# A change to a kernel

A Trainium2 kernel in raw Bass. Each change is traced through the code before it is run; then its result is given, and at the end why.

## The inputs

From the reference program:

~~~python
kernel_name = 'mk_metaformer_d2_conv_nchw96_r2_c54151'
~~~

The reference program's inputs, by name, type and shape:

~~~text
x: float32 [16, 48, 64, 64]
L0_conv_dw_w: float32 [4, 48, 1, 3, 3]
L0_conv_dw_b: float32 [4, 48]
L0_conv_pw_w: float32 [4, 48, 48, 1, 1]
L0_conv_pw_b: float32 [4, 48]
L0_conv_router_w: float32 [4, 48]
L0_conv_router_b: float32 [4]
L0_ffn_W1: float32 [192, 48]
L0_ffn_b1: float32 [192]
L0_ffn_W2: float32 [48, 192]
L0_ffn_b2: float32 [48]
L1_conv_ln_w: float32 [48]
L1_conv_ln_b: float32 [48]
L1_conv_in_w: float32 [4, 192, 48]
L1_conv_conv_w: float32 [4, 96, 4]
L1_conv_conv_b: float32 [4, 96]
L1_conv_xp_w: float32 [4, 38, 96]
L1_conv_dt_w: float32 [4, 96, 6]
L1_conv_dt_b: float32 [4, 96]
L1_conv_A_log: float32 [4, 96, 16]
L1_conv_Dp: float32 [4, 96]
L1_conv_out_w: float32 [4, 48, 96]
L1_ffn_W1: float32 [192, 48]
L1_ffn_b1: float32 [192]
L1_ffn_W2: float32 [48, 192]
L1_ffn_b2: float32 [48]
~~~

## The kernel

This version passes the check below. Parts that the changes do not touch are left out, as marked.

~~~python
from contextlib import ExitStack
import numpy as np
import concourse.bass as bass
from concourse import mybir
F32 = mybir.dt.float32
F16 = mybir.dt.float16
F8 = mybir.dt.float8e5
ALU = mybir.AluOpType
ACT = mybir.ActivationFunctionType
AXX = mybir.AxisListType.X
B, C, H, W = 16, 48, 64, 64
R = 2 * C
PX = H * W
PAIRS = B // 2
CH = 512
NCH = PX // CH
# ... lines 17 to 22 stand in the diff
GB = 4
NG = GRP // GB
ST = GRP * 2
QH = H // 2
L = QH * QH
DI = 2 * C
NS = 16
KC = 4
PADL = KC - 1
DG = 128 // NS
G = DI // DG
BLK = 32
ROWG = 128 // BLK
GPB = BLK // DG
QUADS = 4
UNITS = 2 * QUADS
TRIO = 3
# ... lines 40 to 59 left out
LN_DEPTH = 2
WIN = (ROWS + 2) * HP
ARENA = 30300
WS = KC + 3
HALF = 64
SM = TAPS + 2
def program(nc, a):
# ... lines 67 to 69 left out
    def sem(name):
        return ctx.enter_context(nc.semaphore(name))
    with ctx:
        ident = sb("ident", [128, 128])
        turn_by = sb("turn_by", [R, R + 2])
        centre = turn_by[:, 0:R]
        of_image = sb("of_image", [R, 2])
        average = sb("average", [R, R])
# ... lines 78 to 86 left out
        router_b = sb("router_b", [R, E])
        rank = sb("rank", [R, E])
        eps = sb("eps", [128, 3])
        w1 = sb("w1", [R, 2, 3, 128], F8)
        w2 = sb("w2", [128, 2, 3, R], F8)
        b1q = sb("b1q", [128, 2, 2], F8)
        b2q = sb("b2q", [R, 2], F8)
        b1 = sb("b1", [128, 2, 2])
        b2 = sb("b2", [R, 2])
        ln_wb = sb("ln_wb", [R, 2])
        a_all = sb("a_all", [128, QUADS, G])
        small_all = sb("small_all", [DI, QUADS, WS])
        w_dbc = sb("w_dbc", [DI, QUADS, DI + 2 * NS])
        xp_rep = sb("xp_rep", [DI, 2, 128])
        w_in = sb("w_in", [R, QUADS, 3, DI])
        wo = sb("wo", [DI, QUADS, HALF])
        dskip = sb("dskip", [DI, QUADS, DI])
# ... lines 104 to 108 left out
        sel_small = sb("sel_small", [R, SM])
# ... lines 110 to 119 left out
        arena = sb("arena", [128, ARENA])
        top = [0]
        def cut(rows, n, dt=F32, at=None):
            if at is None:
                at = top[0]
                top[0] += n
            v = arena[0:rows, at:at + n]
            return v if dt == F32 else v.bitcast(dt)
        padded = cut(R, HP * HP).rearrange("p (h w) -> p h w", h=HP)
        pix = cut(128, GRP * R).rearrange("p (g r) -> p g r", g=GRP)
        pix2 = cut(128, GRP * R).rearrange("p (g r) -> p g r", g=GRP)
        turned = cut(128, GRP * (R + 2)).rearrange("p (g r) -> p g r", g=GRP)
        sq = cut(R, LN_DEPTH * CH).rearrange("p (b n) -> p b n", b=LN_DEPTH)
        lnv = cut(R, LN_DEPTH * CH).rearrange("p (b n) -> p b n", b=LN_DEPTH)
        rstd = cut(R, LN_DEPTH * CH).rearrange("p (b n) -> p b n", b=LN_DEPTH)
# ... lines 135 to 140 stand in the diff
        h8 = cut(128, 2 * 3 * CH // 4, F8).rearrange("p (b n) -> p b n", b=2)
# ... lines 142 to 148 stand in the diff
        b2f = cut(R, 2)
        xp_dt = cut(6, QUADS * DI).rearrange("p (q d) -> p q d", q=QUADS)
        dt_w = cut(6, QUADS * DI).rearrange("p (q d) -> p q d", q=QUADS)
        a_log = cut(128, QUADS * G).rearrange("p (q g) -> p q g", q=QUADS)
# ... lines 153 to 158 stand in the diff
        xi = two_of(cut(DI, 2 * L))
        sz = two_of(cut(DI, 2 * L))
        yz = two_of(cut(DI, 2 * L))
        bmat = two_of(cut(128, 2 * L))
# ... lines 163 to 170 left out
        gel = cut(R, CH)
        assert top[0] <= ARENA, top[0]
        win = x[:, 0:2 * WIN].rearrange("p (i h w) -> p i h w", i=2, w=HP)
        xr = x[:, 2 * WIN:2 * WIN + 2 * CH].rearrange("p (i n) -> p i n", i=2)
        pwb = x[:, 2 * WIN + 2 * CH:2 * WIN + 3 * CH]
        diag = x[:, PX - TAPS * R:PX].rearrange("p (t m) -> p t m", t=TAPS)
        assert 2 * WIN + 3 * CH <= PX - TAPS * R
        ps = ctx.enter_context(nc.psum_tensor("ps", [128, 8, 512], F32))
# ... lines 179 to 184 stand in the diff
        x_in = sem("x_in")
        out_stored = [sem(f"out_stored{j}") for j in range(NCH)]
        x_spilled = sem("x_spilled")
        x_back = sem("x_back")
# ... lines 189 to 192 left out
        taps_ps = sem("taps_ps")
# ... lines 194 to 203 left out
        dve_chain = sem("dve_chain")
        yb_ready = sem("yb_ready")
        router_lhs = sem("router_lhs")
        logits_ready = sem("logits_ready")
# ... lines 208 to 211 left out
        gelu_ready = sem("gelu_ready")
# ... lines 213 to 253 left out
        h_ready = sem("h_ready")
        pr_ready = sem("pr_ready")
        last_pr = sem("last_pr")
        y_acc = sem("y_acc")
# ... lines 258 to 269 stand in the diff
        ]
        CONST_IN = 16 * len(loads)
        LN_FIRST, LN_PAIR = 3 * NCH, 3 * NCH
        T_IN, C_COL, T_ROW, C_ROW, T_NORM, T_OUT, C_INVH, T_BACK, C_INVW = range(9)
# ... lines 274 to 294 left out
        TR = R + 2
        MID = (H // 2) * W + W // 2
        centre_ps = ps[:, 4, GB * TR:GB * TR + 2]
        logits = ps[0:R, 6, GB * (R + 2):GB * (R + 2) + E]
        D_SUMS, D_MASKED, D_VAR2, D_NORMED2 = 1, 2, 4, 6
        A_SQUARE = 1
# ... lines 301 to 307 stand in the diff
        def image(t):
            return t.rearrange("p (h w) -> p h w", w=W)
        def taps_of(window, k):
            dy, dx = divmod(k, 3)
            return window[:, dy:dy + ROWS, dx:dx + W]
        def stream_parts(first, last):
            if first:
                return ("ffn0",) * NCH + ("norm",) * NCH
            if last:
                return ("ffn1",) * NCH
            return ("ffn1",) * NCH + ("ffn0",) * NCH + ("norm",) * NCH
# ... lines 319 to 321 left out
        def is_ffn(parts, t):
            return 0 <= t < len(parts) and parts[t] != "norm"
# ... lines 324 to 329 left out
        def scan_stage(prep, first, step, conv, last, early=lambda slot, v: None):
            for slot in range(G):
                early(slot, 0)
                prep(slot, 0)
            first()
            for v in range(UNITS):
                for m in range(G):
                    if v + 1 < UNITS:
                        early(m, v + 1)
# ... lines 339 to 342 left out
            last()
# ... lines 344 to 351 left out
            return divmod(n, G)
        def settled(eng):
            eng.nop(nofuse=True)
# ... lines 355 to 363 stand in the diff
                def shifted(v):
                    q, i = divmod(v, 2)
                    if v >= 2:
                        sync.wait_ge(z_ps, 2 * (p * UNITS + v - 1))
                    for h in range(2):
                        sync.dma_start(xs[h * C:(h + 1) * C, i, PADL - h:XSW],
                                       xq[i * C:(i + 1) * C, q * L:q * L + XSW - PADL + h]).then_inc(xs_in[i], 16)
                def spread_delta(v, m):
# ... lines 372 to 374 left out
                    if m == 0:
                        sync.wait_ge(delta_out, (p * UNITS + v + 1) * 16)
                        settled(sync)
# ... lines 378 to 382 left out
                def spread_state(v, k, dst, landed, freed, count):
                    sync.wait_ge(bc_out, bc_count(p, v) * 16)
                    if v >= 2:
                        settled(sync)
                        sync.wait_ge(freed, count)
                    rows = slice(DI + k * NS, DI + (k + 1) * NS)
                    sync.dma_start(dst[:, v % 2, :],
# ... lines 390 to 395 left out
                def load_window(t):
                    i = t % 2
                    if t >= 2:
                        sync.wait_ge(taps_ps, (p + 1) * NCH + t - 1)
                        settled(sync)
                        sync.wait_ge(xm_out[i], 16 * (p * (NCH // 2) + t // 2))
                    sync.dma_start(win[:, i], a["pn"][:, t * ROWS:t * ROWS + ROWS + 2, :]).then_inc(conv_in[i], 16)
                    sync.dma_start(xr[:, i, :], a["x"][p + 1][:, t * CH:(t + 1) * CH]).then_inc(conv_in[i], 16)
                def store_mixed(t):
                    sync.wait_ge(xm_ready, (p + 1) * NCH + t + 1)
                    sync.dma_start(a["xm"][:, t * CH:(t + 1) * CH], xr[:, t % 2, :]).then_inc(xm_out[t % 2], 16)
# ... lines 407 to 425 left out
                if not last:
# ... lines 427 to 429 left out
                    sync.dma_start(a["pn"], padded).then_inc(pn_out, 16)
# ... lines 431 to 433 left out
                settled(sync)
                sync.wait_ge(pix_vec, p * VEC_PAIR + vec_before(T_NORM) + NG // 4)
                if not last:
                    settled(sync)
                    sync.wait_ge(pn_out, (p + 1) * 16)
                shifted(0)
                shifted(1)
                if not last:
# ... lines 442 to 444 left out
                if not last:
                    store_mixed(NCH - 1)
                    for i in range(2):
                        sync.wait_ge(xm_out[i], (p + 1) * 16 * (NCH // 2))
                        settled(sync)
                    sync.dma_start(x[:], a["xsp"]).then_inc(x_back, 16)
                    sync.wait_ge(mo_copied, (p + 1) * 2 * QUADS)
                    sync.dma_start(xin, a["x"][p + 2]).then_inc(x_in, 16)
                    sync.wait_ge(pix_ps, p * PS_PAIR + turned_out(NG - 1))
                    sync.dma_start(col, a["xm"]).then_inc(xm_in, 16)
                for j in range(NCH):
                    sync.wait_ge(ffn_done, p * 2 * NCH + NCH + j + 1)
                    sync.dma_start(a["out"][p][:, j * CH:(j + 1) * CH],
                                   x[:, j * CH:(j + 1) * CH]).then_inc(out_stored[j], 16)
            for p in range(0, PAIRS - 1):
                pair(p, False)
            pair(PAIRS - 1, True)
            for j in range(NCH):
# ... lines 463 to 473 stand in the diff
                pe.wait_ge(ffn_done, P * 2 * NCH + MID // CH + 1)
                pe.matmul(ps[0:R, 4, 0:2], centre, x[:, MID:MID + 2], start=True, stop=True).then_inc(centre_row, 1)
            def turn_in(P, n):
# ... lines 477 to 481 left out
                if n >= 4:
                    pe.wait_ge(pix_act, P * ACT_PAIR + act_before(T_IN) + n - 3)
                    settled(pe)
                    pe.wait_ge(ln_act, P * LN_ACT + A_SQUARE + n - 4)
                    settled(pe)
                if n == 4:
                    pe.wait_ge(centre_ready, P + 1)
                    settled(pe)
                pe.wait_ge(ffn_done, P * 2 * NCH + c + 1)
                for g in range(GB):
                    px = (c * GB + g) * 128
                    mm = pe.matmul(ps[:, 4 + n % 4, g * TR:(g + 1) * TR], x[:, px:px + 128], turn_by[:],
                                   start=True, stop=True)
                mm.then_inc(pix_ps, 1)
# ... lines 496 to 499 left out
            def stream(n0, f0, parts, ready, src, P):
                for t in range(len(parts) + 3):
                    if 0 <= t - 1 < len(parts):
                        j, n = (t - 1) % NCH, n0 + t - 1
                        pe.wait_ge(squared, n + 1)
                        if not (parts[0] == "norm" and t - 1 < LN_DEPTH):
                            pe.wait_ge(logged, n - LN_DEPTH + 1)
                        pe.matmul(ps[0:R, LN_DEPTH + j % LN_DEPTH, :], average[:], sq[:, j % LN_DEPTH, :],
                                  start=True, stop=True).then_inc(averaged, 1)
                    if t < len(parts):
                        j, n = t % NCH, n0 + t
                        ready(t)
                        if not (parts[0] == "norm" and t < LN_DEPTH):
                            pe.wait_ge(normed, n - LN_DEPTH + 1)
                        pe.matmul(ps[0:R, j % LN_DEPTH, :], centre, src[parts[t]][:, j * CH:(j + 1) * CH],
                                  start=True, stop=True).then_inc(centred, 1)
                    if is_ffn(parts, t - 2):
                        j = t - 2
                        layer = int(parts[j] == "ffn1")
                        pe.wait_ge(normed, n0 + j + 1)
                        if j == 0:
                            ready(NCH - 1)
                        if j > 0:
                            pe.wait_ge(hf_ready, f0 + j)
                        settled(pe)
                        for b in range(3):
                            mm = pe.matmul(ps[:, 4 + b, :], w1[:, layer, b, :], xq8[:, j % 2, :],
                                           start=True, stop=True)
                        mm.then_inc(fc1_ready, 1)
                    if is_ffn(parts, t - 3):
                        j = t - 3
                        layer = int(parts[j] == "ffn1")
                        pe.wait_ge(h8_ready, f0 + j + 1)
                        if j > 0:
                            pe.wait_ge(yf_ready, f0 + j)
                        settled(pe)
                        for b in range(3):
                            mm = pe.matmul(ps[0:R, 7, :], w2[:, layer, b, :],
                                           h8[:, j % 2, b * CH:(b + 1) * CH],
                                           start=(b == 0), stop=(b == 2))
                        mm.then_inc(fc2_ready, 1)
                    n = turned_in(parts, t)
                    if n == 0:
                        take_middle(P)
                    if n:
                        turn_in(P, n - 1)
# ... lines 546 to 548 left out
            def turn(src, rows_in, rows_out, ready, chunks=range(NG), banks=range(NG)):
                for c in chunks:
                    ready(c)
                    for g in range(GB):
                        mm = pe.transpose(ps[0:rows_out, banks[c], g * rows_in:(g + 1) * rows_in],
                                          src(c * GB + g), ident[0:rows_in, 0:rows_in])
                    mm.then_inc(pix_ps, 1)
            def transform(src, mat, ready, chunks=range(NG), banks=range(NG)):
                for c in chunks:
                    ready(c)
                    for g in range(GB):
                        mm = pe.matmul(ps[0:R, banks[c], g * 128:(g + 1) * 128], src(c * GB + g), mat[:],
                                       start=True, stop=True)
                    mm.then_inc(pix_ps, 1)
            def first_ready(t):
                if t == 0:
# ... lines 565 to 586 stand in the diff
                              start=True, stop=True).then_inc(pw_ps, 1)
            stream(NCH, 0, stream_parts(True, False), first_ready, {"ffn0": col, "norm": xin}, 0)
            def pair(p, last):
                pe.wait_ge(normed, p * LN_PAIR + LN_FIRST)
                if not last:
# ... lines 592 to 597 left out
                def all_evacuated(stage):
                    def ready(c):
                        if c == 0:
                            pe.wait_ge(pix_act, p * ACT_PAIR + act_before(stage))
                            settled(pe)
# ... lines 603 to 613 left out
                settled(pe)
                pe.wait_ge(pix_vec, p * VEC_PAIR + vec_before(C_INVH))
                settled(pe)
                def project_in(V, q, i, c):
                    for j in range(2):
                        mm = pe.matmul(ps[0:DI, 6 + c, :], w_in[:, q, j, :],
                                       xs[:, i, c * 512 + 2 * j:c * 512 + 2 * j + 512],
                                       start=(j == 0), stop=(j == 1))
                    mm.then_inc(xi_ps, 1)
# ... lines 623 to 633 left out
                def prep_first():
# ... lines 635 to 639 left out
                    for c in range(2):
                        pe.wait_ge(xi_ready, 2 * V + c + 1)
                        of_xi(DI, 6 + c, w_dbc[:, 0, 0:DI], 0, c).then_inc(dt_ready, 1)
# ... lines 643 to 655 left out
                def prep(slot, v):
# ... lines 657 to 673 left out
                    if slot == PE_DBC:
                        for c in range(2):
                            pe.wait_ge(sz_ready, 2 * V + c + 1)
                            of_xi(128, 6 + c, w_dbc[:, q, :], i, c).then_inc(dt_ready, 1)
# ... lines 678 to 702 left out
                def states(v, r):
# ... lines 704 to 708 left out
                    for c in range(2):
                        for b in range(TRIO):
                            mm = pe.matmul(ps[b * BLK:(b + 1) * BLK, c, :], gather[:, r, :],
                                           hs[:, (r * TRIO + b) % HSS, c * 512:(c + 1) * 512],
                                           start=False, stop=(r == GPB - 1), skip_group_check=True)
                    mm.then_inc(y_acc, 1)
                def project(q, c, bank):
                    pe.wait_ge(yz_ready, p * UNITS + 2 * q + 2)
                    for i in range(2):
                        mm = pe.matmul(ps[i * HALF:(i + 1) * HALF, bank, :], wo[:, q, :],
                                       yz[:, i, c * 512:(c + 1) * 512], start=True, stop=True,
                                       skip_group_check=True)
                    mm.then_inc(mo_ready, 1)
# ... lines 722 to 752 left out
                def conv(slot, v):
# ... lines 754 to 760 left out
                    if slot in CONV_TAPS:
# ... lines 762 to 770 left out
                        for k in CONV_TAPS[slot]:
                            mm = pe.matmul(ps[0:R, 7, :], diag[:, k, :], taps_of(win[:, v % 2], k),
                                           start=(k == 0), stop=(k == TAPS - 1), skip_group_check=True)
                        if k == TAPS - 1:
                            mm.then_inc(taps_ps, 1)
                    if slot == PE_PW:
                        pe.wait_ge(gelu_ready, (p + 1) * NCH + v + 1)
# ... lines 778 to 793 left out
                def final():
# ... lines 795 to 797 left out
                    settled(pe)
                    project(QUADS - 1, 0, 6)
                    if not last:
# ... lines 801 to 804 left out
                settled(pe)
# ... lines 806 to 810 left out
                def ready(t):
# ... lines 812 to 815 left out
                    if t == 2 * NCH:
                        pe.wait_ge(x_in, (p + 3) * 16)
                stream(p * LN_PAIR + LN_FIRST, p * 2 * NCH + NCH, stream_parts(False, last), ready,
                       {"ffn1": x, "ffn0": col, "norm": xin}, p + 1)
            for p in range(0, PAIRS - 1):
                pair(p, False)
# ... lines 822 to 832 stand in the diff
                bank = ps[:, 4 + n % 4, 0:GB * TR]
                act.activation(flat(turned)[:, c * GB * TR:(c + 1) * GB * TR], bank, ACT.Copy).then_inc(pix_act, 1)
                act.activation(pix2[:, c * GB:(c + 1) * GB, :],
                               bank.rearrange("p (g r) -> p g r", g=GB)[:, :, 0:R],
                               ACT.Square).then_inc(ln_act, 1)
            def stream(n0, f0, parts, P):
                for t in range(len(parts) + 3):
                    if 0 <= t - 1 < len(parts):
                        k, n = (t - 1) % LN_DEPTH, n0 + t - 1
                        e = int(parts[t - 1] != "norm")
                        old = not (parts[0] == "norm" and t - 1 < LN_DEPTH)
                        act.wait_ge(averaged, n + 1)
                        if old:
                            act.wait_ge(rstd_ready, n - LN_DEPTH + 1)
                        act.activation(lnv[:, k, :], ps[0:R, LN_DEPTH + k, :], ACT.Ln,
                                       bias=eps[0:R, e:e + 1]).then_inc(logged, 1)
                        act.wait_ge(logged, n + 1)
                        if old:
                            act.wait_ge(normed, n - LN_DEPTH + 1)
                        act.activation(rstd[:, k, :], lnv[:, k, :], ACT.Exp, scale=-0.5).then_inc(rstd_ready, 1)
                    if t < len(parts):
                        k, n = t % LN_DEPTH, n0 + t
                        act.wait_ge(centred, n + 1)
                        if not (parts[0] == "norm" and t < LN_DEPTH):
                            act.wait_ge(averaged, n - LN_DEPTH + 1)
                        act.activation(sq[:, k, :], ps[0:R, k, :], ACT.Square).then_inc(squared, 1)
                    if is_ffn(parts, t - 2):
                        j = t - 2
                        act.wait_ge(fc1_ready, f0 + j + 1)
                        if j >= 2:
                            act.wait_ge(hr_ready, 2 * (f0 + j - 1))
                        act.activation(hf[:, j % 2, :], ps[:, 4:7, :].rearrange("p b n -> p (b n)"),
                                       ACT.Copy).then_inc(hf_ready, 1)
                    if turned_in(parts, t):
                        turn_in(P, turned_in(parts, t) - 1)
            def router(count):
                act.wait_ge(logit_max, count)
                act.activation(rt[:, 1, :], rt[:, 0, :], ACT.Exp, bias=rs[:, 0:1]).then_inc(exps_ready, 1)
            def evac(p, stage, dst, rows, cols):
                for c in range(SIZE[stage]):
                    act.wait_ge(pix_ps, p * PS_PAIR + ps_before(stage) + c + 1)
                    act.activation(dst[:, c * cols:(c + 1) * cols], ps[0:rows, c, 0:cols],
                                   ACT.Copy).then_inc(pix_act, 1)
            def evac_turned(p, dst, done, chunks=range(NG), banks=range(NG)):
                turned = dst[:].rearrange("p (v u) -> p u v", u=W)
                for c in chunks:
                    act.wait_ge(pix_ps, p * PS_PAIR + done(c))
                    act.activation(turned[:, 2 * GB * c:2 * GB * (c + 1), :],
# ... lines 881 to 895 stand in the diff
                    act.wait_ge(pw_ps, j + 1)
                    if j >= 2:
                        act.wait_ge(xm_ready, j - 1)
# ... lines 899 to 904 stand in the diff
                act.wait_ge(ln_dve, p * LN_DVE + D_SUMS)
                act.activation(nrm[:, 1, :], nrm[:, 0, :], ACT.Ln, bias=eps[:, 0:1],
                               scale=1.0 / C).then_inc(ln_act, 1)
                act.activation(nrm[:, 3, :], nrm[:, 0, :], ACT.Ln).then_inc(ln_act, 1)
                act.wait_ge(ln_act, l0 + A_LOG_V)
                act.activation(nrm[:, 2, :], nrm[:, 1, :], ACT.Exp, scale=-0.5).then_inc(ln_act, 1)
                act.wait_ge(ln_act, l0 + A_LOG_S)
                act.activation(nrm[:, 4, :], nrm[:, 3, :], ACT.Exp, scale=0.5).then_inc(ln_act, 1)
            def rest(p, last):
# ... lines 914 to 916 left out
                if not last:
# ... lines 918 to 920 left out
                for c in range(NCR):
                    act.wait_ge(pix_ps, p * PS_PAIR + ps_before(C_ROW) + c + 1)
                    part = slice(c * 512, (c + 1) * 512)
                    act.activation(flat(xd[:])[:, part], ps[:, c, :], ACT.Copy).then_inc(pix_act, 1)
                    act.activation(flat(pix)[:, part], ps[:, c, :], ACT.Square).then_inc(ln_act, 1)
                for h in range(2):
                    part = slice(h * (ST // 2), (h + 1) * (ST // 2))
                    act.wait_ge(ln_dve, d0 + D_VAR2 + h)
                    act.activation(st[:, 2, part], st[:, 1, part], ACT.Ln, bias=eps[:, 1:2],
                                   scale=1.0 / C).then_inc(ln_act, 1)
                    act.wait_ge(ln_act, l0 + A_LOG2 + 2 * h)
                    act.activation(st[:, 3, part], st[:, 2, part], ACT.Exp, scale=-0.5).then_inc(ln_act, 1)
# ... lines 933 to 939 left out
                part = lambda t, c: t[:, c * 512:(c + 1) * 512]
                def silu_xi(v):
# ... lines 942 to 945 left out
                    for c in range(2):
                        act.wait_ge(xi_ps, 2 * V + c + 1)
                        act.activation(part(xi[:, i, :], c), ps[0:DI, 6 + c, :], ACT.Silu,
                                       bias=small_all[:, q, KC:KC + 1]).then_inc(xi_ready, 1)
# ... lines 950 to 957 left out
                def softplus(v):
# ... lines 959 to 963 left out
                    for c in range(2):
                        act.wait_ge(dt_ready, 2 * V + c + 1)
                        act.activation(part(delta, c), ps[0:DI, 6 + c, :], ACT.Softplus,
                                       bias=small_all[:, v // 2, KC + 1:KC + 2]).then_inc(delta_ready, 1)
                def first_states(c, bank, made, dst, kept):
                    act.wait_ge(made, 2 * p + c + 1)
                    act.activation(part(dst[:, 0, :], c), ps[:, bank, :], ACT.Copy).then_inc(kept, 1)
# ... lines 971 to 987 left out
                def early(slot, v):
# ... lines 989 to 1024 left out
                def decay(v, m):
# ... lines 1026 to 1029 left out
                    act.activation(da[:, m % DAS, :], dbc[:, m % DBC, :], ACT.Exp,
                                   scale=a_all[:, v // 2, m:m + 1]).then_inc(da_ready, 1)
# ... lines 1032 to 1068 left out
                def gelu(v):
                    act.preload_act_table(ACT.Gelu)
                    act.wait_ge(taps_ps, (p + 1) * NCH + v + 1)
                    if v:
                        act.wait_ge(pw_ps, (p + 1) * NCH + v)
                    act.activation(gel, ps[0:R, 7, :], ACT.Gelu,
                                   bias=sel_small[:, TAPS:TAPS + 1]).then_inc(gelu_ready, 1)
                    exp_table()
                def final():
                    if not last:
# ... lines 1079 to 1081 left out
                scan_stage(prep, first, step, lambda slot, v: None, final, early)
                evac_turned(p, xq, inverted, evens(NG // 2, NG), INV_BANK)
                evac(p, T_BACK, flat(pix), 128, GB * R)
                stream(p * LN_PAIR + LN_FIRST, p * 2 * NCH + NCH, stream_parts(False, last), p + 1)
            roots(0)
            for p in range(0, PAIRS - 2):
                rest(p, False)
                roots(p + 1)
            rest(PAIRS - 2, False)
            roots(PAIRS - 1)
# ... lines 1092 to 1114 stand in the diff
                dve.wait_ge(dve_chain, base[0] + steps[0])
            rows = lambda t: t.rearrange("p g (i c) -> p (g i) c", c=C)
            half = lambda t, h: t[:, h * (GRP // 2):(h + 1) * (GRP // 2), :]
            half_st = lambda k, h: st[:, k, h * (ST // 2):(h + 1) * (ST // 2)]
# ... lines 1119 to 1121 left out
            def point_turn(P):
                dve.wait_ge(centre_row, P + 1)
                dve.tensor_tensor(turn_by[:, R:TR], ps[0:R, 4, 0:1].broadcast_to([R, 2]), of_image[:],
                                  ALU.mult).then_inc(cvec_ready, 1)
# ... lines 1126 to 1130 left out
            def stream(n0, f0, parts, edged, P):
                for t in range(1, len(parts) + 4):
# ... lines 1133 to 1138 left out
                    if is_ffn(parts, t - 1):
# ... lines 1140 to 1144 left out
                        dve.tensor_tensor(xq8[:, j % 2, :], ps[0:R, j % 2, :], rstd[:, j % 2, :],
                                          ALU.mult, saturate=False).then_inc(normed, 1)
                    elif t - 1 < len(parts):
# ... lines 1148 to 1152 left out
                        dve.tensor_tensor(rows, image(ps[0:R, j % LN_DEPTH, :]), image(rstd[:, j % LN_DEPTH, :]),
                                          ALU.mult).then_inc(normed, 1)
# ... lines 1155 to 1158 left out
                    if is_ffn(parts, t - 2):
# ... lines 1160 to 1164 left out
                        dve.tensor_scalar(hr[:, j % 2, 0:2 * CH], hf[:, j % 2, 0:2 * CH],
                                          b1[:, layer, 0:1], 0.0, ALU.add, ALU.max).then_inc(hr_ready, 1)
                        dve.tensor_scalar(hr[:, j % 2, 2 * CH:], hf[:, j % 2, 2 * CH:],
                                          b1[:, layer, 1:2], 0.0, ALU.add, ALU.max).then_inc(hr_ready, 1)
                    if is_ffn(parts, t - 4):
# ... lines 1170 to 1174 left out
                        dve.tensor_scalar(yb[:, j % 2, :], yf[:, j % 2, :], b2[:, layer:layer + 1], None,
                                          ALU.add).then_inc(yb_ready, 1)
                    if is_ffn(parts, t - 2):
# ... lines 1178 to 1182 left out
                        dve.tensor_copy(h8[:, j % 2, :], hr[:, j % 2, :], saturate=False).then_inc(h8_ready, 1)
# ... lines 1184 to 1190 left out
            def router_pool():
                link(dve.reduce_sum(pooled[:], chunk_sums[:], AXX))
                dve.tensor_scalar(pool_lhs[:], pool_mask[:], pooled[:, 0:1], None,
                                  ALU.mult).then_inc(router_lhs, 1)
            def router_max(count):
                dve.wait_ge(logits_ready, count)
                link(dve.tensor_tensor(rt[:, 0, :], logits, router_b[:], ALU.add))
                link(dve.reduce_max(rs[:, 1:2], rt[:, 0, :], AXX))
                dve.tensor_scalar(rs[:, 0:1], rs[:, 1:2], -1.0, None, ALU.mult).then_inc(logit_max, 1)
            def router_choose(count):
                dve.wait_ge(exps_ready, count)
                link(dve.reduce_sum(rs[:, 2:3], rt[:, 1, :], AXX))
                link(dve.reciprocal(rs[:, 3:4], rs[:, 2:3]))
                link(dve.tensor_scalar(rt[:, 2, :], rt[:, 1, :], rs[:, 3:4], None, ALU.mult))
                link(dve.reduce_max(rs[:, 4:5], rt[:, 2, :], AXX))
                link(dve.tensor_scalar(rt[:, 3, :], rt[:, 2, :], rs[:, 4:5], None, ALU.is_equal))
                link(dve.tensor_tensor(rt[:, 4, :], rt[:, 3, :], rank[:], ALU.mult))
                link(dve.reduce_max(rs[:, 5:6], rt[:, 4, :], AXX))
                link(dve.tensor_scalar(rt[:, 5, :], rt[:, 4, :], rs[:, 5:6], None, ALU.is_equal))
                link(dve.tensor_scalar(rs[:, 6:7], rs[:, 4:5], 1e-8, None, ALU.add))
                link(dve.reciprocal(rs[:, 7:8], rs[:, 6:7]))
                link(dve.tensor_tensor(rs[:, 3:4], rs[:, 4:5], rs[:, 7:8], ALU.mult))
                for tab, out in ((tab_small, sel_small), (tab_pw, sel_pw)):
                    link(dve.tensor_scalar(out[:], tab[:, 0, :], rt[:, 5, 0:1], None, ALU.mult))
                    for e in range(1, E):
                        link(dve.scalar_tensor_tensor(out=out[:], in0=tab[:, e, :], scalar=rt[:, 5, e:e + 1],
                                                      in1=out[:], op0=ALU.mult, op1=ALU.add))
                dve.tensor_scalar(pw_gated[:], sel_pw[:], rs[:, 3:4], None, ALU.mult)
                dve.tensor_scalar(pw_bias[:], sel_small[:, TAPS + 1:TAPS + 2], rs[:, 3:4], None, ALU.mult)
                dve.tensor_tensor(diag, ident[0:R, 0:R].rearrange("p (o m) -> p o m", o=1)
# ... lines 1221 to 1230 stand in the diff
                turned = dst[:].rearrange("p (v u) -> p u v", u=W)
                for c in chunks:
                    dve.wait_ge(pix_ps, p * PS_PAIR + done(c))
# ... lines 1234 to 1240 stand in the diff
                by_image = lambda t: t.rearrange("p (g i) -> p g i", i=2)
                def scale(src, k, h):
                    by_row = lambda t: half(t, h).rearrange("p g (i c) -> p g i c", c=C)
                    dve.tensor_tensor(by_row(pix), by_row(src),
                                      half_st(k, h).rearrange("p (g i o) -> p g i o", i=2, o=1)
                                      .broadcast_to([128, GRP // 2, 2, C]), ALU.mult).then_inc(ln_dve, 1)
                sum_squares(p, NG - 1).then_inc(ln_dve, 1)
                if not last:
                    router_pool()
                dve.wait_ge(ln_act, a0 + A_RSTD)
                link(dve.tensor_tensor(by_image(st[:, 0, :]), turned[:, :, R:TR], by_image(nrm[:, 2, 0:ST]),
                                       ALU.mult))
                link(dve.tensor_tensor(by_image(st[:, 1, :]), by_image(st[:, 0, :]),
                                       of_centre(nrm[:, 2, ST:ST + 2]), ALU.mult))
                dve.wait_ge(ln_act, a0 + A_ROOT)
                link(dve.tensor_tensor(nrm[:, 5, :], nrm[:, 2, :], nrm[:, 4, :], ALU.mult))
                link(dve.tensor_tensor(by_image(st[:, 5, :]), by_image(nrm[:, 5, 0:ST]),
                                       of_centre(nrm[:, 5, ST:ST + 2]), ALU.mult))
                link(dve.tensor_scalar(st[:, 6, :], st[:, 5, :], 1e-6, 0.7, ALU.add, ALU.mult))
                link(dve.tensor_tensor(st[:, 5, :], st[:, 1, :], st[:, 6, :], ALU.is_ge))
                link(dve.tensor_tensor(st[:, 7, :], st[:, 5, :], nrm[:, 2, 0:ST], ALU.mult))
                scale(turned[:, :, 0:R], 7, 0)
                if not last:
# ... lines 1264 to 1266 left out
                if not last:
# ... lines 1268 to 1276 left out
                for c in odds(0, NG):
                    dve.wait_ge(pix_ps, p * PS_PAIR + ps_before(T_NORM) + c + 1)
                    w0 = 2 * GB * c
                    dve.tensor_scalar(xq4[:, w0 // QH, w0 % QH:w0 % QH + 2 * GB],
                                      ps[0:R, c, :].rearrange("p (w a h) -> p w a h", a=2, h=QH),
# ... lines 1282 to 1288 stand in the diff
                    dve.tensor_tensor(u[:, 0, :], delta, xi[:, 0, :], ALU.mult).then_inc(u_ready, 1)
                def add_back(chunks):
                    for c in chunks:
                        dve.wait_ge(pix_ps, p * PS_PAIR + turned_out(c))
                        part = xd[:, c * GB:(c + 1) * GB, :].rearrange("p g (i c) -> p g i c", i=2)
                        back = ps[:, TURN_BANK[c], :].rearrange("p (g i c) -> p g i c", i=2, c=HALF)
                        dve.tensor_tensor(part, part, back[:, :, :, 0:C], ALU.add).then_inc(pix_dve, 1)
                def step(v, m):
# ... lines 1297 to 1304 left out
                    dve.tensor_tensor(driven, driven, bmat[:, v % 2, :], ALU.mult).then_inc(bu_ready, 1)
# ... lines 1306 to 1309 left out
                    dve.tensor_tensor_scan(hs[:, m % HSS, :], da[:, m % DAS, :], driven, 0.0,
                                           ALU.mult, ALU.add).then_inc(h_ready, 1)
                    if v == UNITS - 1 and m in DVE_TURN:
                        add_back(DVE_TURN[m])
                def final():
# ... lines 1315 to 1318 left out
                    dve.tensor_tensor(hs[:, slot, :], hs[:, slot, :], cmat[:, i, :],
                                      ALU.mult).then_inc(last_pr, 1)
# ... lines 1321 to 1323 left out
                    dve.tensor_tensor(yz[:, i, :], two(0, DI), sz[:, i, :], ALU.mult).then_inc(yz_ready, 1)
# ... lines 1325 to 1331 left out
                if not last:
                    dve.wait_ge(x_back, (p + 1) * 16)
                for c in range(NG):
                    dve.wait_ge(pix_ps, p * PS_PAIR + ps_before(C_INVW) + c + 1)
                    part = x[:, c * 512:(c + 1) * 512]
                    dve.tensor_tensor(part, part, ps[0:R, c, :], ALU.add).then_inc(pix_dve, 1)
                stream(p * LN_PAIR + LN_FIRST, p * 2 * NCH + NCH, stream_parts(False, last), 2 * (p + 2), p + 1)
                assert last or steps[0] == CHAIN, steps
            linked = both_norms(0, False)
            for p in range(0, PAIRS - 2):
                rest(p, False, linked)
                both_norms(p + 1, False)
            rest(PAIRS - 2, False, linked)
            linked = both_norms(PAIRS - 1, True)
# ... lines 1346 to 1352 stand in the diff
                pool.memset(padded[:, 1:1 + H, 0:HP:HP - 1], 0.0).then_inc(borders, 1)
            def ffn(layer, f0, stored):
                for j in range(NCH):
# ... lines 1356 to 1358 left out
                    part = slice(j * CH, (j + 1) * CH)
                    pool.tensor_tensor(x[:, part], (x if layer else col)[:, part], yb[:, j % 2, :],
                                       ALU.add).then_inc(ffn_done, 1)
            edges()
            for j in range(NCH):
                pool.wait_ge(pwb_ready, j + 1)
                part = slice(j * CH, (j + 1) * CH)
                pool.tensor_tensor(col[:, part], xin[:, part], pwb0[:, j % 2, :], ALU.add).then_inc(xm_ready, 1)
            ffn(0, 0, None)
            def pair(p, last):
                pool.wait_ge(pix_act, p * ACT_PAIR + act_before(T_NORM) + NG // 4)
                settled(pool)
                pool.wait_ge(pix_vec, p * VEC_PAIR + vec_before(T_NORM) + NG // 4)
                if not last:
                    settled(pool)
                    pool.wait_ge(pn_out, (p + 1) * 16)
                settled(pool)
                pool.memset(xs[:, :, 0:PADL], 0.0).then_inc(xs_zero, 1)
                def prep(slot, v):
                    V = p * UNITS + v
                    i = v % 2
                    if slot == POOL_U and v:
# ... lines 1381 to 1383 left out
                        pool.tensor_tensor(u[:, i, :], delta, xi[:, i, :], ALU.mult).then_inc(u_ready, 1)
                def step(v, m):
# ... lines 1386 to 1391 left out
                    if v < UNITS - 1 or m < G - 1:
                        pool.wait_ge(h_ready, n + 1)
                        product = hs[:, m % HSS, :]
                        pool.tensor_tensor(product, product, cmat[:, v % 2, :],
                                           ALU.mult).then_inc(pr_ready, 1)
                    if m == POOL_GATE and v:
                        gate(v - 1)
                def gate(v):
                    V = p * UNITS + v
                    pool.wait_ge(y_copied, p * (UNITS - 1) + v + 1)
                    pool.tensor_tensor(yz[:, v % 2, :], yz[:, v % 2, :], sz[:, v % 2, :],
                                       ALU.mult).then_inc(yz_ready, 1)
                def mix(t):
# ... lines 1405 to 1407 left out
                    pool.tensor_tensor(xr[:, i, :], xr[:, i, :], pwb, ALU.add).then_inc(xm_ready, 1)
# ... lines 1409 to 1429 left out
def constants():
# ... lines 1431 to 1444 left out
    return {
# ... lines 1446 to 1454 left out
        "rank": np.tile(np.arange(E, 0, -1, dtype=np.float32), (R, 1)),
        "eps": np.tile(np.array([1e-6, 1e-5, 1.0], np.float32), (128, 1)),
    }
def layouts(v):
# ... lines 1459 to 1473 left out
    o["router_b"] = np.tile(f["L0_conv_router_b"], (R, 1))
    w1 = np.zeros((R, 2, 3, 128), np.float32)
    w2 = np.zeros((128, 2, 3, R), np.float32)
    b1 = np.zeros((128, 2, 2), np.float32)
    b2 = np.zeros((R, 2), np.float32)
# ... lines 1479 to 1496 left out
    rank = xp.shape[1] - 2 * NS
# ... lines 1498 to 1512 left out
    steps = [b * GPB + r for r in range(GPB) for b in range(TRIO)]
# ... lines 1514 to 1531 left out
~~~

## The check

Each version is built for the chip and then run in the instruction-level simulator with its race detector on. The run must end, and the outputs must be finite and agree with the reference within bounds. A version can fail by a data race, a semaphore race, a deadlock, NaN or inf, wrong values, a read of memory that it has not written, or a refusal by the build. The simulator fills memory that was never written with NaN and refuses most reads of bytes that still belong to an earlier tile. The race detector takes semaphore waits and drains, with what follows from them, as order. Queue order serves between TensorE's matmuls and transposes, except in the row-tile case below; on another engine it does not order a compute instruction's write after an earlier compute instruction's read, whatever the distance. It also counts as data races, when nothing orders them, two engines on one PSUM bank and 32-partition quadrant, reads included; two matmuls from different row tiles of one tiling mode into one bank and quadrant; and two Pool instructions in which different Q7 cores both read or both write the same 16 partitions, the cores being counted from each operand's start partition. A wait on an engine's compute instruction covers its earlier compute instructions. Most reads of SBUF or PSUM bytes last written under another tensor's name are refused, padding included.

## Change 1, to the kernel above

~~~diff
--- before.py
+++ after.py
@@ -17,6 +17,8 @@
 ROWS = CH // W
 E = 4
 TAPS = 9
+PE_TAPS = 4
+WARM_EARLY = 16
 HP = H + 2
 HID = 4 * C
 GRP = 32
@@ -135,6 +137,7 @@
         gel0 = cut(R, 2 * CH).rearrange("p (b n) -> p b n", b=2)
         pwb0 = cut(R, 2 * CH).rearrange("p (b n) -> p b n", b=2)
         xin = cut(R, PX)
+        gel0_end = top[0]
         xq8 = cut(R, 2 * CH // 4, F8).rearrange("p (b n) -> p b n", b=2)
         hf = cut(128, 2 * 3 * CH // 2, F16).rearrange("p (b n) -> p b n", b=2)
         hr = cut(128, 2 * 3 * CH // 2, F16).rearrange("p (b n) -> p b n", b=2)
@@ -142,7 +145,8 @@
         yf = cut(R, 2 * CH // 2, F16).rearrange("p (b n) -> p b n", b=2)
         yb = cut(R, 2 * CH // 2, F16).rearrange("p (b n) -> p b n", b=2)
         assert top[0] <= ARENA
-        top[0] = 0
+        setup_at = gel0_end
+        top[0] = setup_at
         w1f = cut(R, 2 * 3 * 128).rearrange("p (l b m) -> p l b m", l=2, b=3)
         w2f = cut(128, 2 * 3 * R).rearrange("p (l b m) -> p l b m", l=2, b=3)
         b1f = cut(128, 4).rearrange("p (l b) -> p l b", l=2)
@@ -153,6 +157,7 @@
         a_exp = cut(128, QUADS * G).rearrange("p (q g) -> p q g", q=QUADS)
         wi_raw = cut(R, QUADS * 3 * DI).rearrange("p (q j d) -> p q j d", q=QUADS, j=3)
         cw = cut(R, QUADS * 3 * DI).rearrange("p (q j d) -> p q j d", q=QUADS, j=3)
+        assert top[0] <= ARENA, top[0]
         top[0] = 0
         two_of = lambda t: t.rearrange("p (i n) -> p i n", i=2)
         xs = cut(R, 2 * XSW).rearrange("p (i n) -> p i n", i=2)
@@ -179,6 +184,9 @@
         def two(b, rows=128):
             return ps[0:rows, b:b + 2, :].rearrange("p b n -> p (b n)")
         const_in = sem("const_in")
+        early_in = sem("early_in")
+        first_x = [sem(f"first_x{j}") for j in range(3)]
+        conv_sum = sem("conv_sum")
         setup_dve = sem("setup_dve")
         setup_pe = sem("setup_pe")
         setup_act = sem("setup_act")
@@ -258,12 +266,14 @@
         yz_ready = sem("yz_ready")
         y_copied = sem("y_copied")
         mo_ready = sem("mo_ready")
+        early = [(centre, "centre"), (average[:], "average"), (eps[:], "eps")]
+        EARLY_IN = 16 * len(early)
         loads = [
-            (ident[:], "ident"), (centre, "centre"), (of_image[:], "of_image"), (average[:], "average"),
+            (ident[:], "ident"), (of_image[:], "of_image"),
             (pool_mask[:], "pool_mask"), (dct_t[:], "dct_t"), (dct_i[:], "dct_i"),
             (sel_centre[:], "sel_centre"), (spread[:], "spread"), (gather[:], "gather"),
             (tab_small[:], "tab_small"), (tab_pw[:], "tab_pw"), (router_w[:], "router_w"),
-            (router_b[:], "router_b"), (rank[:], "rank"), (eps[:], "eps"), (w1f, "w1"),
+            (router_b[:], "router_b"), (rank[:], "rank"), (w1f, "w1"),
             (w2f, "w2"), (b1f, "b1"), (b2f, "b2"), (ln_wb[:], "ln_wb"), (xp_dt, "xp_dt"),
             (dt_w, "dt_w"), (a_log, "a_log"), (small_all[:], "small"),
             (w_dbc[:, :, DI:], "xp_bc"), (xp_rep[:], "xp_rep"), (wi_raw, "wi_raw"), (cw, "conv_bc"), (wo[:], "wo"),
@@ -301,7 +311,7 @@
         A_LOG_V, A_LOG_S, A_RSTD, A_ROOT = range(NG + 1, NG + 5)
         A_SQUARE2, A_LOG2 = NG + 5, NG + 5 + NCR
         LN_DVE, LN_ACT = 7, A_LOG2 + 3
-        PROLOGUE, CHAIN = 24, 30
+        PROLOGUE, CHAIN = 24 + 1 + NCH * (TAPS - PE_TAPS), 30
         XSL = 16 * 2
         def flat(t):
             return t.rearrange("p g r -> p (g r)")
@@ -355,9 +365,13 @@
         block = ctx.enter_context(nc.Block())
         @block.sync
         def _(sync):
+            for dst, name in early:
+                sync.dma_start(dst, a[name]).then_inc(early_in, 16)
+            for j in range(4):
+                part = slice(j * 2 * CH, (j + 1) * 2 * CH)
+                sync.dma_start(xin[:, part], a["x"][0][:, part]).then_inc(first_x[j] if j < 3 else x_in, 16)
             for dst, name in loads:
                 sync.dma_start(dst, a[name]).then_inc(const_in, 16)
-            sync.dma_start(xin, a["x"][0]).then_inc(x_in, 16)
             sync.wait_ge(xm_ready, NCH)
             sync.dma_start(xin, a["x"][1]).then_inc(x_in, 16)
             def pair(p, last):
@@ -463,11 +477,9 @@
                 sync.wait_ge(out_stored[j], 16 * PAIRS)
         @block.tensor
         def _(pe):
-            pe.wait_ge(const_in, CONST_IN)
-            for q in range(QUADS):
-                mm = pe.matmul(ps[0:DI, q, 0:DI], xp_dt[:, q, :], dt_w[:, q, :], start=True, stop=True)
-            mm.then_inc(setup_pe, 1)
-            pe.wait_ge(setup_dve, 1)
+            pe.wait_ge(early_in, EARLY_IN)
+            for _ in range(WARM_EARLY):
+                pe.matmul(ps[R:128, 7, 0:R], average[:, 0:128 - R], average[:], start=True, stop=True)
             def take_middle(P):
                 pe.wait_ge(hf_ready, P * 2 * NCH + NCH)
                 settled(pe)
@@ -565,22 +577,31 @@
                     pe.wait_ge(xm_ready, NCH)
                 if t == NCH:
                     pe.wait_ge(x_in, 32)
-            pe.wait_ge(x_in, 16)
-            stream(0, 0, ("norm",) * NCH, lambda t: None, {"norm": xin}, None)
+            def part_ready(t):
+                if t % 2 == 0:
+                    pe.wait_ge(first_x[t // 2] if t < 6 else x_in, 16)
+            stream(0, 0, ("norm",) * NCH, part_ready, {"norm": xin}, None)
             router(1)
+            pe.wait_ge(const_in, CONST_IN)
+            for q in range(QUADS):
+                mm = pe.matmul(ps[0:DI, 4 + q, 0:DI], xp_dt[:, q, :], dt_w[:, q, :], start=True, stop=True)
+            mm.then_inc(setup_pe, 1)
             pe.wait_ge(expert_ready, 1)
+            settled(pe)
             for t in range(NCH + 1):
                 if t < NCH:
                     if t >= 4:
-                        pe.wait_ge(gelu_ready, t - 3)
-                    for k in range(TAPS):
+                        pe.wait_ge(conv_sum, t - 3)
+                    for k in range(PE_TAPS):
                         mm = pe.matmul(ps[0:R, t % 4, :], diag[:, k, :],
                                        taps_of(padded[:, t * ROWS:t * ROWS + ROWS + 2, :], k),
-                                       start=(k == 0), stop=(k == TAPS - 1))
+                                       start=(k == 0), stop=(k == PE_TAPS - 1))
                     mm.then_inc(taps_ps, 1)
                 if t >= 1:
                     j = t - 1
                     pe.wait_ge(gelu_ready, j + 1)
+                    if j == 0:
+                        pe.wait_ge(setup_dve, 1)
                     if j >= 4:
                         pe.wait_ge(pwb_ready, j - 3)
                     pe.matmul(ps[0:R, 4 + j % 4, :], pw_gated[:], gel0[:, j % 2, :],
@@ -822,11 +843,9 @@
             pair(PAIRS - 1, True)
         @block.scalar
         def _(act):
-            act.wait_ge(const_in, CONST_IN)
+            act.wait_ge(early_in, EARLY_IN)
             exp_table = lambda: act.preload_act_table_set("natural_log_exp_and_others")
             exp_table()
-            act.activation(a_exp, a_log, ACT.Exp).then_inc(setup_act, 1)
-            act.wait_ge(setup_dve, 1)
             def turn_in(P, n):
                 c = IN_ORDER[n]
                 act.wait_ge(pix_ps, P * PS_PAIR + ps_before(T_IN) + n + 1)
@@ -881,15 +900,17 @@
                                    ps[0:R, banks[c], :].rearrange("p (u v) -> p u v", v=W),
                                    ACT.Copy).then_inc(pix_act, 1)
             stream(0, 0, ("norm",) * NCH, None)
+            act.wait_ge(const_in, CONST_IN)
+            act.activation(a_exp, a_log, ACT.Exp).then_inc(setup_act, 1)
             router(1)
             act.preload_act_table(ACT.Gelu)
             act.wait_ge(expert_ready, 1)
             for t in range(NCH + 1):
                 if t < NCH:
-                    act.wait_ge(taps_ps, t + 1)
+                    act.wait_ge(conv_sum, t + 1)
                     if t >= 2:
                         act.wait_ge(pw_ps, t - 1)
-                    act.activation(gel0[:, t % 2, :], ps[0:R, t % 4, :], ACT.Gelu,
+                    act.activation(gel0[:, t % 2, :], sq[:, t % 2, :], ACT.Gelu,
                                    bias=sel_small[:, TAPS:TAPS + 1]).then_inc(gelu_ready, 1)
                 if t >= 1:
                     j = t - 1
@@ -899,6 +920,7 @@
                     act.activation(pwb0[:, j % 2, :], ps[0:R, 4 + j % 4, :], ACT.Identity,
                                    bias=pw_bias[:, 0:1]).then_inc(pwb_ready, 1)
             exp_table()
+            act.wait_ge(setup_dve, 1)
             stream(NCH, 0, stream_parts(True, False), 0)
             def roots(p):
                 l0 = p * LN_ACT
@@ -1092,23 +1114,7 @@
             rest(PAIRS - 1, True)
         @block.vector
         def _(dve):
-            dve.wait_ge(const_in, CONST_IN)
-            for f, r in ((w1f, w1[:]), (w2f, w2[:]), (b1f, b1q[:]), (b2f, b2q[:])):
-                last = dve.tensor_copy(r, f, saturate=False)
-            last.then_inc(dve_chain, 1)
-            dve.wait_ge(dve_chain, 1)
-            dve.tensor_copy(b1[:], b1q[:])
-            dve.tensor_copy(b2[:], b2q[:])
-            dve.wait_ge(setup_act, 1)
-            dve.tensor_scalar(a_all[:], a_exp, -1.0, None, ALU.mult)
-            dve.tensor_tensor(w_in[:], wi_raw, cw, ALU.mult)
-            for q in range(QUADS):
-                dve.tensor_scalar(dskip[:, q, :], ident[0:DI, 0:DI], small_all[:, q, KC + 2:KC + 3], None,
-                                  ALU.mult)
-            dve.wait_ge(setup_pe, 1)
-            dve.tensor_copy(w_dbc[:, :, 0:DI], ps[0:DI, 0:QUADS, 0:DI]).then_inc(setup_dve, 1)
-            dve.wait_ge(setup_dve, 1)
-            base, steps = [1], [0]
+            base, steps = [0], [0]
             def link(ins):
                 steps[0] += 1
                 ins.then_inc(dve_chain, 1)
@@ -1221,10 +1227,41 @@
                                   .broadcast_to([R, TAPS, R]),
                                   sel_small[:, 0:TAPS].rearrange("p (t o) -> p t o", o=1)
                                   .broadcast_to([R, TAPS, R]), ALU.mult).then_inc(expert_ready, 1)
+            def setup():
+                for f, r in ((w1f, w1[:]), (w2f, w2[:]), (b1f, b1q[:])):
+                    dve.tensor_copy(r, f, saturate=False)
+                link(dve.tensor_copy(b2q[:], b2f, saturate=False))
+                dve.tensor_copy(b1[:], b1q[:])
+                dve.tensor_copy(b2[:], b2q[:])
+                dve.wait_ge(setup_act, 1)
+                dve.tensor_scalar(a_all[:], a_exp, -1.0, None, ALU.mult)
+                dve.tensor_tensor(w_in[:], wi_raw, cw, ALU.mult)
+                for q in range(QUADS):
+                    dve.tensor_scalar(dskip[:, q, :], ident[0:DI, 0:DI], small_all[:, q, KC + 2:KC + 3], None,
+                                      ALU.mult)
+                dve.wait_ge(setup_pe, 1)
+                dve.tensor_copy(w_dbc[:, :, 0:DI], ps[0:DI, 4:4 + QUADS, 0:DI]).then_inc(setup_dve, 1)
+            def conv_taps(t):
+                if t >= 2:
+                    dve.wait_ge(gelu_ready, t - 1)
+                part = sq[:, t % 2, :]
+                shifted = lambda k: taps_of(padded[:, t * ROWS:t * ROWS + ROWS + 2, :], k)
+                link(dve.tensor_scalar(image(part), shifted(PE_TAPS), sel_small[:, PE_TAPS:PE_TAPS + 1], None,
+                                       ALU.mult))
+                for k in range(PE_TAPS + 1, TAPS):
+                    link(dve.scalar_tensor_tensor(out=image(part), in0=shifted(k), scalar=sel_small[:, k:k + 1],
+                                                  in1=image(part), op0=ALU.mult, op1=ALU.add))
+                dve.wait_ge(taps_ps, t + 1)
+                dve.tensor_tensor(part, part, ps[0:R, t % 4, :], ALU.add).then_inc(conv_sum, 1)
             stream(0, 0, ("norm",) * NCH, 2, None)
+            dve.wait_ge(const_in, CONST_IN)
             router_pool()
             router_max(1)
             router_choose(1)
+            conv_taps(0)
+            setup()
+            for t in range(1, NCH):
+                conv_taps(t)
             stream(NCH, 0, stream_parts(True, False), 2, 0)
             assert steps[0] == PROLOGUE, steps
             def evac_turned(p, dst, done, chunks, banks=range(NG)):
@@ -1234,7 +1271,7 @@
                     dve.tensor_copy(turned[:, 2 * GB * c:2 * GB * (c + 1), :],
                                     ps[0:R, banks[c], :].rearrange("p (u v) -> p u v", v=W)).then_inc(pix_vec, 1)
             def both_norms(p, last):
-                base[0], steps[0] = p * CHAIN + 1 + PROLOGUE, 0
+                base[0], steps[0] = p * CHAIN + PROLOGUE, 0
                 a0 = p * LN_ACT
                 spread_c = lambda t: t.rearrange("p (s o) -> p s o", o=1).broadcast_to([128, t.shape[1], C])
                 of_centre = lambda t: t.rearrange("p (o i) -> p o i", o=1).broadcast_to([128, GRP, 2])
@@ -1282,7 +1319,7 @@
                                       ln_wb[:, 0:1], ln_wb[:, 1:2], ALU.mult, ALU.add).then_inc(pix_vec, 1)
                 return steps[0]
             def rest(p, last, linked):
-                base[0], steps[0] = p * CHAIN + 1 + PROLOGUE, linked
+                base[0], steps[0] = p * CHAIN + PROLOGUE, linked
                 def first():
                     V = p * UNITS
                     dve.wait_ge(delta_ready, 2 * V + 2)
@@ -1346,7 +1383,6 @@
             rest(PAIRS - 1, True, linked)
         @block.gpsimd
         def _(pool):
-            pool.wait_ge(setup_dve, 1)
             def edges():
                 settled(pool)
                 pool.memset(padded[:, 0:HP:HP - 1, :], 0.0).then_inc(borders, 1)
~~~

### Trace

1. The diff, in order.
- Constants: `PE_TAPS = 4`, `WARM_EARLY = 16`.
- Arena: `gel0_end` is taken after `xin`, and the setup tensors start there instead of at 0. A new assert follows `cw`.
- Semaphores: `early_in`, `first_x[0..2]` and `conv_sum` are new.
- Loads: `centre`, `average` and `eps` move to `early`.
- `PROLOGUE` becomes 24 + 1 + 8*5 = 65.
- Sync: early loads, then `xin` in four parts, then the constants.
- PE: 16 warm matmuls into bank 7. The `xp_dt` matmuls move after `router(1)` and from banks 0-3 to banks 4-7. The conv uses 4 taps, `conv_sum` replaces `gelu_ready`, and a `setup_dve` wait is added at j == 0.
- ACT: `a_exp` comes after the norm stream, Gelu reads `sq`, and the `setup_dve` wait moves.
- DVE: `setup()` and `conv_taps()` are added, and `base` starts at 0.
- Pool: the `setup_dve` wait goes.

2. Arena sum in columns. padded 4356, pix 3072, pix2 3072 and turned 3136 give 13636. sq, lnv and rstd (1024 each) give 16708. gel0 and pwb0 (1024 each) and xin 4096 give `gel0_end` = 22852. The setup tensors are 768 + 576 + 4 + 2 + 384 + 384 + 48 + 48 + 1152 + 1152 = 4518, ending at 27370, under 30300. Space closes.

3. Does the setup region meet later writers? xq8 starts at 22852, hf at 23108, hr at 24644, h8 at 26180.
- DVE writes xq8 over w1f, which DVE itself read. The link on `b2q` waits for `dve_chain` after those reads.
- DVE reads `wi_raw` and `cw` with no link, but `conv_taps(1)` links afterwards, before hr and h8 are written.
- DVE waits `setup_pe` and `setup_act`, so the PE reads of `xp_dt`/`dt_w` and the ACT read of `a_log` are over.
- ACT writes hf after `act.wait_ge(setup_dve, 1)`.
All of these close.

4. Pool without its wait: `edges()` writes `padded` at columns 0..4355. The setup tensors no longer sit there, so the old reason for the wait is gone. Closed.

5. First x parts: `first_x[j]` guards t = 0, 2, 4, and `x_in` at 16 guards t = 6. Each part is 1024 columns, two chunks of 512. The second load of `xin` takes `x_in` to 32 and follows `xm_ready` at NCH. Each semaphore carries one DMA in flight. Closed.

6. Early constants: the PE stream reads `centre` and `average`, and ACT reads `eps`. Both wait `early_in` at 48, the full count of three DMAs. DVE's printed norm lines read PSUM and `rstd` only, and `const_in` is awaited before the router. Closed on the printed lines.

7. Warm matmuls: `ps[R:128, 7, 0:R]` is partitions 96-127 with M = 32 from `average[:, 0:32]`, K = 96, N = 96. The column tile starts at 96, which the Trainium skill's TensorE page allows (0/32/64/96). No other engine uses bank 7 in the norm stream, whose banks are 0-3. Repeated PE writes are in queue order. Closed.

8. Moved `xp_dt` matmuls. The PE order is now:
`router(1)`, `pe.wait_ge(const_in, CONST_IN)`, four matmuls into `ps[0:DI, 4 + q, 0:DI]`, then `pe.wait_ge(expert_ready, 1)`.
At q = 2 the output is `ps[0:96, 6, 0:96]`: bank 6, quadrants 0-2. The router output is `logits = ps[0:R, 6, GB * (R + 2):GB * (R + 2) + E]`: bank 6, partitions 0-95, columns 392-395.
Who reads `logits`? DVE in `router_max(1)`: `dve.wait_ge(logits_ready, count)` and then `tensor_tensor(rt[:, 0, :], logits, router_b[:], ALU.add)`.
Is that read ordered against the q = 2 matmul?

9. From PE's side, the awaited events before q = 2 are `early_in`, those of the norm stream, the router's left-hand side and `const_in`. DVE's `logits` read comes after the logits matmul itself, so no event before that matmul covers it. `early_in` and `const_in` come from DMAs only. The first printed wait on a DVE event after the read is `expert_ready`, which stands behind the four matmuls. From DVE's side, the read waits `logits_ready` only, and `setup_pe` is awaited much later, in `setup()`. So q = 2 and the read are unordered in both directions. The PE router body is left out; only a wait in it on `logit_max` or similar after the logits matmul could order them, and no printed line shows one. Before the change, the next PE write after the router stood behind `expert_ready`, so no such wait was needed.

10. Do disjoint columns help? No. The Trainium skill's PSUM page says that a collision goes by bank and 32-partition quadrant, not address, and the check counts it so. In time the two are also close: q = 2 follows the logits matmul after two small matmuls, while DVE starts its read on that matmul's semaphore.

11. Reuse of banks 4-7 afterwards: DVE copies `ps[0:DI, 4:4 + QUADS, 0:DI]` and increments `setup_dve`. PE waits `setup_dve` at j == 0 before `pw_gated` goes to bank 4. Closed.

12. Conv handshake. At t = 0, DVE writes `sq[:, 0]`. PE's old read for `average` is behind averaged, logged, `rstd_ready` and DVE's own wait. Each link waits, so the in-place chain is ordered. Then `taps_ps` at 1 is awaited, the add runs and `conv_sum` goes to 1. At t = 2 it waits `gelu_ready` at 1, so ACT's read of slot 0 is over. At t = 4, PE waits `conv_sum` at 1 before rewriting bank 0. At t = 7, DVE waits `gelu_ready` at 6 and PE waits `conv_sum` at 4. ACT rewrites `sq` in the next stream after `pw_ps`, which follows `gelu_ready`. Closed.

13. Deadlock? `conv_taps(0)` needs only the PE taps, and `setup()` needs `setup_act` (ACT, before its router) and `setup_pe` (PE, before `expert_ready`). PE's `setup_dve` wait at t = 1 comes after taps 0 and 1 are issued. No cycle.

14. Chain count: the router links are 1 + 2 + 11 + 8 = 22, and the old constant 24 includes two in left-out lines. The new ones are `b2q` 1 and 8*5 = 40, matching the added 41. The old increment behind `base` = 1 is removed and `base` is 0, and both later bases drop the 1. Closed.

15. Weighing: one fault stands. The relocated matmul for q = 2 writes bank 6, quadrants 0-2, with nothing ordering it against DVE's read of `logits` in the same bank. It is reached in the prologue before any wrong value can reach an output, and the lack of order holds on every schedule unless the unseen router body waits. The forecast is a data race reported as a PSUM bank conflict.

Verdict before the run: it fails with a data race (chance of passing: 7 in 100).

### Result

The version failed with a data race.

~~~text
PsumBankConflict: PSUM bank conflict (core 0): DVE READ(ps) and the earlier PE WRITE(ps) both use PSUM bank 6, partitions 0-31, and nothing orders them: the earlier instruction is PE instruction #36 and engine DVE is only synchronized with PE instructions through #33.
Prior Instruction I-3022 :  PE Matmult out=[dt.float32@ps_set+3072:[[4096, 96], [1, 96]]] in=[dt.float32@arena_set+24778:[[30300, 6], [1, 96]], dt.float32@arena_set+24394:[[30300, 6], [1, 96]]] start_tensor_calc=True stop_tensor_calc=True tile_size=(32, 128) tile_position=(0, 0) 
Current Instruction I-23077 : DVE TensorTensor wait:S[logits_ready]>=1 out=[dt.float32@rt_set:[[32, 96], [1, 4]]] in=[dt.float32@ps_set+3464:[[4096, 96], [1, 4]], dt.float32@router_b_set:[[4, 96], [1, 4]]] op=AluOpType.add  update:S[dve_chain]++1
~~~

## Trying a fix

Steps 8 and 9 found this: `ps_set+3072` is the q = 2 write, bank 6; `ps_set+3464` is DVE's `logits` read at column 392. DVE knows PE only through #33, the write is #36. The matmuls must follow `expert_ready`, which stands behind that read.

~~~diff
--- before.py
+++ after.py
@@ -583,10 +583,10 @@
             stream(0, 0, ("norm",) * NCH, part_ready, {"norm": xin}, None)
             router(1)
+            pe.wait_ge(expert_ready, 1)
+            settled(pe)
             pe.wait_ge(const_in, CONST_IN)
             for q in range(QUADS):
                 mm = pe.matmul(ps[0:DI, 4 + q, 0:DI], xp_dt[:, q, :], dt_w[:, q, :], start=True, stop=True)
             mm.then_inc(setup_pe, 1)
-            pe.wait_ge(expert_ready, 1)
-            settled(pe)
             for t in range(NCH + 1):
                 if t < NCH:
~~~

`expert_ready` comes from DVE after its `logits` read, so the four matmuls now follow that read. DVE awaits `setup_pe` only after signalling `expert_ready` and after `conv_taps(0)`, whose PE taps wait for nothing from `setup()`, so no cycle appears. Bank 4 is not rewritten before `setup_dve`. Counts and space stay unchanged. The remaining risk is a later fault hidden by this one, perhaps in left-out lines; passing is likely. Chance of passing: 86 in 100.

The patched version passed the check.

The run confirms that ordering the moved matmuls behind `expert_ready` closes the conflict and that no other fault shows; the patched version was not run on a chip. It adds more order than needed: q = 0, 1 and 3 avoid bank 6, and "must follow `expert_ready`" is too strong, since a wait for `logit_max` would order q = 2 as well. It gives up overlap of these matmuls with DVE's expert choice.

## Why change 1 failed

The deciding rule, from the check and the Trainium skill's PSUM page, goes by bank and 32-partition quadrant, so disjoint columns give no protection. Before the change the setup matmuls ran before the norm stream, and the next printed PE write after the router stood behind `expert_ready`. The PSUM page reports a hardware error and wrong read data when a TensorE write and a VectorE read overlap there, so on a chip the logits that DVE reads can come back wrong.

The trace in hindsight. Steps 8 to 10 decided it, and they hold. The arena sum of step 2 agrees with the message's operands: `xp_dt` at q = 2 falls on 24394 and `dt_w` on 24778. Step 9 left the unseen router body open; the message closes that, since it reports the read and the write unordered. Step 14 rested partly on left-out lines for two of the 24 old links. The patched version keeps the arena layout, the `conv_sum` handshake, banks 4-7 and the new chain count, which supports steps 3, 11, 12 and 14 under the simulator. Step 13's cycle check named the old place of the matmuls; the pass shows no deadlock at the new one.

To carry over. When matmuls are moved in the PE stream or to other PSUM banks, list every access that another engine makes to those banks around the new place. Check that something orders each of them with the matmuls, before or after, counting by bank and quadrant rather than by column.
